# Tail blocks of the conditional linear kernel: scaling moved wholly to the Vector engine, with a new chunking of the last block and a merged weight-evacuation helper

A Trainium2 kernel in raw Bass, reviewed for correctness before it was run.

## The reference

~~~python
import numpy as np
import jax
import jax.numpy as jnp
def _softmax(x, axis=-1):
    return jax.nn.softmax(x, axis=axis)
def _gelu(x):
    return jax.nn.gelu(x, approximate=True)
def _silu(x):
    return jax.nn.silu(x)
def _sigmoid(x):
    return jax.nn.sigmoid(x)
def _layernorm(x, axis=-1, eps=1e-05):
    m = jnp.mean(x, axis=axis, keepdims=True)
    v = jnp.var(x, axis=axis, keepdims=True)
    return (x - m) / jnp.sqrt(v + eps)
def _scatter_add(tgt, idx, src, axis=0):
    return tgt.at[idx].add(src)
def _segment_sum(src, seg, n):
    return jax.ops.segment_sum(src, seg, n)
kernel_name = 'mk_cond_resid_d1_seqx_r4_12d635'
def setup_inputs(seed: int=0):
    np.random.seed(seed)
    _w = jnp.asarray
    def _rec_inputs():
        import jax
        import jax.numpy as jnp
        _rk = jax.random.key(seed)
        x = -7.109e-05 + 0.9999 * jax.random.normal(jax.random.fold_in(_rk, 1), (32, 64, 1024), jnp.float32)
        _lenS = 64 - jax.random.randint(jax.random.fold_in(_rk, 7), (32,), 0, max(1, 64 // 4) + 1, jnp.int32)
        _lenS2 = 64 - jax.random.randint(jax.random.fold_in(_rk, 8), (32,), 0, max(1, 64 // 4) + 1, jnp.int32)
        condB_scale = 0.000342416 + 0.0128191 * jax.random.normal(jax.random.fold_in(_rk, 11), (32,), jnp.float32)
        itok_Bx4096x4096_0_255 = jax.random.randint(jax.random.fold_in(_rk, 12), (32, 1024, 1024), 0, 64, jnp.int32)
        condB_wscale = jax.random.uniform(jax.random.fold_in(_rk, 13), (32,), jnp.float32, 0.0, 0.00091742)
        itok_Bx4096_0_255 = jax.random.randint(jax.random.fold_in(_rk, 15), (32, 1024), 0, 64, jnp.int32)
        condB_bscale = jax.random.uniform(jax.random.fold_in(_rk, 16), (32,), jnp.float32, 0.0, 0.000800939)
        return (x, condB_scale, itok_Bx4096x4096_0_255, condB_wscale, itok_Bx4096_0_255, condB_bscale, _lenS)
    x, condB_scale, itok_Bx4096x4096_0_255, condB_wscale, itok_Bx4096_0_255, condB_bscale, _lenS = _rec_inputs()
    def _L0_cond_setup():
        import jax, jax.numpy as jnp
        import numpy as np
        key = jax.random.key(seed)
        ks = jax.random.split(key, 10)
        N, OUT, IN = (8, 1024, 1024)
        B, S = (8, 512)
        return {'x': jax.random.normal(ks[0], (B, S, IN), dtype=jnp.float32), 'weight': jax.random.normal(ks[1], (OUT, IN), dtype=jnp.float32) * 0.02, 'bias': jax.random.normal(ks[2], (OUT,), dtype=jnp.float32) * 0.02, 'scale': jax.random.normal(ks[3], (N,), dtype=jnp.float32) * 0.01, 'wq': jax.random.randint(ks[4], (N, OUT, IN), 0, 64, dtype=jnp.int32), 'wscale': jax.random.uniform(ks[5], (N,), dtype=jnp.float32) * 0.001, 'wzp': jax.random.randint(ks[6], (N,), 0, 64, dtype=jnp.int32), 'bq': jax.random.randint(ks[7], (N, OUT), 0, 64, dtype=jnp.int32), 'bscale': jax.random.uniform(ks[8], (N,), dtype=jnp.float32) * 0.001, 'bzp': jax.random.randint(ks[9], (N,), 0, 64, dtype=jnp.int32)}
    _L0_cond_all = _L0_cond_setup()
    _L0_cond_in = {k: v for k, v in _L0_cond_all.items() if k in ('weight', 'bias')}
    del _L0_cond_all
    return {'x': x, 'condB_scale': condB_scale, 'itok_Bx4096x4096_0_255': itok_Bx4096x4096_0_255, 'condB_wscale': condB_wscale, 'itok_Bx4096_0_255': itok_Bx4096_0_255, 'condB_bscale': condB_bscale, '_lenS': _lenS, 'L0_cond_weight': _L0_cond_in['weight'], 'L0_cond_bias': _L0_cond_in['bias']}
def reference(x, condB_scale, itok_Bx4096x4096_0_255, condB_wscale, itok_Bx4096_0_255, condB_bscale, _lenS, L0_cond_weight, L0_cond_bias):
    import jax
    import jax.numpy as jnp
    def _L0_cond_ref(x, weight, bias, scale, wq, wscale, wzp, bq, bscale, bzp):
        import jax, jax.numpy as jnp
        import numpy as np
        f32 = jnp.float32
        dW = jnp.einsum('i,ijk->jk', scale * wscale, wq.astype(f32)) + jnp.dot(scale, wzp.astype(f32))
        W = weight + dW
        db = jnp.einsum('i,ij->j', scale * bscale, bq.astype(f32)) + jnp.dot(scale, bzp.astype(f32))
        b = bias + db
        return jnp.einsum('bsi,oi->bso', x, W) + b
    x = x + _L0_cond_ref(x, L0_cond_weight, L0_cond_bias, condB_scale, itok_Bx4096x4096_0_255, condB_wscale, _lenS, itok_Bx4096_0_255, condB_bscale, _lenS)
    return x
_drawn_inputs = setup_inputs
def setup_inputs(seed=0):
    import zlib
    import numpy as np
    out = dict(_drawn_inputs(seed))
    spreads = {}
    factors = {'condB_scale': 38.424,
     'condB_wscale': 200.0,
     'condB_bscale': 200.0,
     'L0_cond_weight': 200.0,
     'L0_cond_bias': 200.0}
    for name, (base, spread) in spreads.items():
        noise = np.random.default_rng([zlib.crc32(name.encode()), seed]).standard_normal(out[name].shape)
        drawn = base * np.exp(spread * noise) if base else spread * noise
        out[name] = jnp.asarray(drawn.astype(out[name].dtype))
    for name, factor in factors.items():
        out[name] = (out[name] * factor).astype(out[name].dtype)
    return out
~~~

## The kernel before

This version passed the check below.

~~~python
from contextlib import ExitStack
import concourse.bass as bass
from concourse import mybir
ALU = mybir.AluOpType
ACT = mybir.ActivationFunctionType
AX = mybir.AxisListType
F32 = mybir.dt.float32
I32 = mybir.dt.int32
P = 128
BANK = 512
RING = 8
X_TILE = 4
def cut(chunks, adapters):
    return [(k0, kc, i0, ni, na) for k0, kc, ni, na in chunks for i0 in range(0, adapters, ni)]
def cond_linear_residual(nc: bass.Bass, x, scale, wq, wscale, bq, bscale, zp, weight, bias, out):
    N, OUT, IN = wq.shape
    TOK = x.shape[0] * x.shape[1]
    KT = IN // P
    TT = TOK // P
    QT = BANK // P
    Q = TT // QT
    NB = OUT // P
    TAIL = 2
    MAIN = NB - TAIL
    EARLY = 2
    assert MAIN % 2 == 0 and TAIL == 2 and Q == 4 and N % 32 == 0 and TAIL <= EARLY
    SLOT = 2 * IN
    MAIN_CUT = [(0, IN, SLOT // IN, 0)]
    TAIL_CUTS = [
        [(0, IN // 2, 4, 0), (IN // 2, IN // 2, 4, 0)],
        [(0, IN // 2, 4, 0), (IN // 2, IN // 4, 8, 0), (3 * IN // 4, IN // 4, 4, 1)],
    ]
    HELP = N // 4
    HELP_KC = IN // 4
    MAIN_TILES = cut(MAIN_CUT, N)
    assert len(MAIN_TILES) % RING == 0
    assert all(na == 0 or (kc == HELP_KC and N // ni * na == HELP) for c in TAIL_CUTS for _, kc, ni, na in c)
    MAIN_STEPS = 1 + N
    def chunk_steps(chunks):
        ends = [1]
        for _, _, ni, na in chunks:
            ends.append(ends[-1] + N // ni * (ni - na) + 1)
        return ends[1:]
    tail_tile, tail_step, tail_chunk = [MAIN * len(MAIN_TILES)], [MAIN * MAIN_STEPS], [MAIN]
    for c in TAIL_CUTS:
        tail_tile.append(tail_tile[-1] + len(cut(c, N)))
        tail_step.append(tail_step[-1] + chunk_steps(c)[-1])
        tail_chunk.append(tail_chunk[-1] + len(c))
    assert X_TILE * IN == 2 * TT * P and 2 * OUT <= TT * P
    x_rows = x.rearrange("b s k -> (b s) k").rearrange("(p t) k -> p t k", t=TT)
    out_rows = out.rearrange("b s o -> (b s) o").rearrange("(p t) o -> p t o", t=TT)
    ctx = ExitStack()
    with ctx:
        def sb(name, shape, dt=F32):
            return ctx.enter_context(nc.sbuf_tensor(name, shape, dt))
        def sem(name):
            return ctx.enter_context(nc.semaphore(name))
        ring = sb("ring", [P, RING, SLOT], I32)
        xT = sb("xT", [P, KT, TOK])
        W = sb("W", [P, 2, IN])
        odd = sb("odd", [P, IN // 2])
        WT = sb("WT", [P, KT, P])
        yT = sb("yT", [P, 2, BANK])
        y = sb("y", [P, MAIN, Q, BANK])
        ident = sb("ident", [P, P])
        scale_all = sb("scale_all", [P, N])
        wscale_all = sb("wscale_all", [P, N])
        zp_all = sb("zp_all", [P, N], I32)
        coef = sb("coef", [P, N])
        zp_terms = sb("zp_terms", [P, N])
        zp_sum = sb("zp_sum", [P, 1])
        bscale_col = sb("bscale_col", [N, 1])
        zp_col = sb("zp_col", [N, 1], I32)
        zp_colf = sb("zp_colf", [N, 1])
        b_coef = sb("b_coef", [N + 1, 1])
        b_col = sb("b_col", [P, NB])
        b_now = sb("b_now", [P, 2])
        acc = ctx.enter_context(nc.psum_tensor("acc", [P, Q, BANK], F32))
        turn = ctx.enter_context(nc.psum_tensor("turn", [P, 2, KT * P], F32))
        tile_loaded = [sem(f"tile_loaded{s}") for s in range(RING)]
        x_loaded = sem("x_loaded")
        weight_loaded = [sem(f"weight_loaded{s}") for s in range(2)]
        coefs_loaded = sem("coefs_loaded")
        bias_loaded = sem("bias_loaded")
        ident_zeroed = sem("ident_zeroed")
        ident_ready = sem("ident_ready")
        setup = sem("setup")
        b_rows_ready = sem("b_rows_ready")
        b_done = sem("b_done")
        b_now_ready = sem("b_now_ready")
        x_turned = sem("x_turned")
        xT_ready = sem("xT_ready")
        summed = sem("summed")
        scaled_ready = sem("scaled_ready")
        scaled_added = sem("scaled_added")
        w_turned = sem("w_turned")
        WT_ready = sem("WT_ready")
        bank_done = sem("bank_done")
        yT_ready = sem("yT_ready")
        y_turned = sem("y_turned")
        banks_free = sem("banks_free")
        early_stored = sem("early_stored")
        late_stored = sem("late_stored")
        block = ctx.enter_context(nc.Block())
        xs = y[:, MAIN - 2:MAIN, :, :].rearrange("p s q n -> p (s q n)").rearrange(
            "p (t k) -> p t k", k=IN)
        bias_rows = y[0:N + 1, MAIN - 3, :, :].rearrange("p q n -> p (q n)")
        b_rows = bias_rows[:, 0:OUT]
        bq_rows = bias_rows[0:N, OUT:2 * OUT].bitcast(I32)
        def tile_view(s, kc, ni):
            return ring[:, s, 0:ni * kc].rearrange("p (i k) -> p i k", i=ni)
        scaled = y[:, (NB - 1) % MAIN, :, :].rearrange("p q n -> p (q n)")[:, 0:HELP * HELP_KC].rearrange(
            "p (i k) -> p i k", i=HELP)
        def last_step(tiles, j, tail=False):
            added_up = sum(i0 + ni == N for _, _, i0, ni, _ in tiles[:j]) if tail else 0
            return 1 + sum(ni - na for _, _, _, ni, na in tiles[:j + 1]) + added_up
        @block.sync
        def _(sp):
            def load_tile(row, tiles, j, s):
                k0, kc, i0, ni, _ = tiles[j]
                sp.dma_start(tile_view(s, kc, ni),
                             wq[i0:i0 + ni, bass.ds(row, P), k0:k0 + kc].rearrange("i p k -> p i k")
                             ).then_inc(tile_loaded[s], 16)
            def everywhere(v):
                return v.rearrange("(a n) -> a n", a=1).to_broadcast([P, N])
            def column(v):
                return v.rearrange("(n a) -> n a", a=1)
            x_every = len(MAIN_TILES) // (TT // X_TILE)
            sp.dma_start(scale_all[:, :], everywhere(scale)).then_inc(coefs_loaded, 16)
            sp.dma_start(wscale_all[:, :], everywhere(wscale)).then_inc(coefs_loaded, 16)
            sp.dma_start(zp_all[:, :], everywhere(zp)).then_inc(coefs_loaded, 16)
            sp.dma_start(W[:, 0, :], weight[0:P, :]).then_inc(weight_loaded[0], 16)
            for j in range(len(MAIN_TILES)):
                if j >= RING:
                    sp.wait_ge(summed, last_step(MAIN_TILES, j - RING))
                load_tile(0, MAIN_TILES, j, j % RING)
                if j == 0:
                    sp.dma_start(b_coef[0:N, :], column(scale)).then_inc(bias_loaded, 16)
                    sp.dma_start(bscale_col[:, :], column(bscale)).then_inc(bias_loaded, 16)
                    sp.dma_start(zp_col[:, :], column(zp)).then_inc(bias_loaded, 16)
                    sp.dma_start(bq_rows[:, :], bq).then_inc(bias_loaded, 16)
                    sp.dma_start(b_rows[N:N + 1, :], bias.rearrange("(a n) -> a n", a=1)
                                 ).then_inc(bias_loaded, 16)
                if j % x_every == x_every - 1:
                    n = j // x_every
                    if n:
                        sp.wait_ge(x_turned, n * X_TILE)
                    sp.dma_start(xs[:, :, :], x_rows[:, n * X_TILE:(n + 1) * X_TILE, :]
                                 ).then_inc(x_loaded, 16)
            sp.dma_start(W[:, 1, :], weight[P:2 * P, :]).then_inc(weight_loaded[1], 16)
            with sp.Fori(1, MAIN) as b:
                for j in range(len(MAIN_TILES)):
                    if j >= RING:
                        sp.wait_ge(summed, b * MAIN_STEPS + last_step(MAIN_TILES, j - RING))
                    else:
                        sp.wait_ge(summed, b * MAIN_STEPS - MAIN_STEPS
                                   + last_step(MAIN_TILES, len(MAIN_TILES) - RING + j))
                    load_tile(b * P, MAIN_TILES, j, j % RING)
            used = [((MAIN - 1) * MAIN_STEPS + last_step(MAIN_TILES, j), 0) for j in range(len(MAIN_TILES))]
            def store(b):
                sp.wait_ge(banks_free, Q + (b + 1) * Q)
                sp.dma_start(out_rows[:, :, b * P:(b + 1) * P],
                             y[:, b % MAIN, :, :].rearrange("p q (t o) -> p (q t) o", o=P)
                             ).then_inc(early_stored if b < EARLY else late_stored, 16)
            for b in range(EARLY):
                store(b)
            for n, chunks in enumerate(TAIL_CUTS):
                tiles = cut(chunks, N)
                for j in range(len(tiles)):
                    g = tail_tile[n] + j
                    steps, scalings = used[len(used) - RING]
                    sp.wait_ge(summed, steps)
                    if scalings:
                        sp.wait_ge(scaled_ready, scalings)
                    load_tile((MAIN + n) * P, tiles, j, g % RING)
                    used.append((tail_step[n] + last_step(tiles, j, tail=True),
                                 used[-1][1] + tiles[j][4]))
            for b in range(EARLY, NB - 1):
                store(b)
            for q in range(Q):
                sp.wait_ge(banks_free, Q + (NB - 1) * Q + q + 1)
                sp.dma_start(out_rows[:, q * QT:(q + 1) * QT, (NB - 1) * P:],
                             y[:, (NB - 1) % MAIN, q, :].rearrange("p (t o) -> p t o", o=P)
                             ).then_inc(late_stored, 16)
            sp.wait_ge(early_stored, 16 * EARLY)
            sp.wait_ge(late_stored, 16 * (NB - 1 - EARLY + Q))
        @block.gpsimd
        def _(pool):
            nc.gpsimd.memset(ident[:, :], 0.0).then_inc(ident_zeroed, 1)
            pool.wait_ge(ident_zeroed, 1)
            nc.gpsimd.affine_select(out=ident[:, :], in_=ident[:, :], compare_op=ALU.not_equal, fill=1.0,
                                    base=0, pattern=[[-1, P]], channel_multiplier=1).then_inc(ident_ready, 1)
        @block.vector
        def _(dve):
            dve.wait_ge(coefs_loaded, 3 * 16)
            nc.vector.tensor_tensor(coef[:, :], scale_all[:, :], wscale_all[:, :], ALU.mult).then_inc(setup, 1)
            nc.vector.tensor_tensor(zp_terms[:, :], scale_all[:, :], zp_all[:, :], ALU.mult).then_inc(setup, 1)
            dve.wait_ge(setup, 2)
            nc.vector.reduce_sum(zp_sum[:, :], zp_terms[:, :], axis=AX.X).then_inc(setup, 1)
            dve.wait_ge(bias_loaded, 5 * 16)
            nc.vector.memset(b_coef[N:N + 1, :], 1.0).then_inc(b_rows_ready, 1)
            nc.vector.tensor_copy(zp_colf[:, :], zp_col[:, :]).then_inc(setup, 1)
            dve.wait_ge(setup, 4)
            nc.vector.tensor_scalar(b_rows[0:N, :], bq_rows[:, :], bscale_col[:, 0:1], zp_colf[:, 0:1],
                                    ALU.mult, ALU.add).then_inc(b_rows_ready, 1)
            dve.wait_ge(ident_ready, 1)
            def sum_block(par, loads, block_index, first_step, uses, tiles):
                dve.wait_ge(weight_loaded[par], 16 * loads)
                diag = W[:, par, bass.ds(block_index * P, P)]
                nc.vector.tensor_tensor(diag, diag, ident[:, :], ALU.add).then_inc(summed, 1)
                step = 1
                for j, (k0, kc, i0, ni, _) in enumerate(tiles):
                    s, use = uses(j)
                    dve.wait_ge(tile_loaded[s], 16 * use)
                    part = W[:, par, k0:k0 + kc]
                    for i in range(ni):
                        dve.wait_ge(summed, first_step + step)
                        nc.vector.scalar_tensor_tensor(
                            out=part, in0=tile_view(s, kc, ni)[:, i, :], scalar=coef[:, i0 + i:i0 + i + 1],
                            in1=part, op0=ALU.mult, op1=ALU.add).then_inc(summed, 1)
                        step += 1
            rounds = len(MAIN_TILES) // RING
            with dve.Fori(0, MAIN // 2) as pair:
                for par in range(2):
                    b = pair * 2 + par
                    sum_block(par, pair + 1, b, b * MAIN_STEPS,
                              lambda j, b=b: (j % RING, b * rounds + (j // RING + 1)), MAIN_TILES)
            def sum_tail_block(n):
                b, tiles = MAIN + n, cut(TAIL_CUTS[n], N)
                dve.wait_ge(weight_loaded[b % 2], 16 * (b // 2 + 1))
                diag = W[:, b % 2, b * P:(b + 1) * P]
                nc.vector.tensor_tensor(diag, diag, ident[:, :], ALU.add).then_inc(summed, 1)
                step = tail_step[n] + 1
                for j, (k0, kc, i0, ni, na) in enumerate(tiles):
                    g = tail_tile[n] + j
                    dve.wait_ge(tile_loaded[g % RING], 16 * (g // RING + 1))
                    part = W[:, b % 2, k0:k0 + kc]
                    if i0 == 0:
                        done = 0
                    for i in range(i0, i0 + ni - na):
                        ints = tile_view(g % RING, kc, ni)[:, i - i0, :]
                        dve.wait_ge(summed, step - 1 if done else step)
                        if done == 1:
                            nc.vector.tensor_scalar(odd[:, 0:kc], ints, coef[:, i:i + 1], None,
                                                    ALU.mult).then_inc(summed, 1)
                        else:
                            add_to = odd[:, 0:kc] if done % 2 else part
                            nc.vector.scalar_tensor_tensor(
                                out=add_to, in0=ints, scalar=coef[:, i:i + 1], in1=add_to,
                                op0=ALU.mult, op1=ALU.add).then_inc(summed, 1)
                        step += 1
                        done += 1
                    if i0 + ni == N:
                        dve.wait_ge(summed, step)
                        nc.vector.tensor_tensor(part, part, odd[:, 0:kc], ALU.add).then_inc(summed, 1)
                        step += 1
            for n in range(TAIL):
                sum_tail_block(n)
            dve.wait_ge(early_stored, 16 * EARLY)
            for q in range(Q):
                dve.wait_ge(y_turned, (NB - 1) * Q + q + 1)
                nc.vector.tensor_copy(y[:, (NB - 1) % MAIN, q, :], acc[:, q, :]).then_inc(banks_free, 1)
        @block.tensor
        def _(pe):
            pe.wait_ge(b_rows_ready, 2)
            for n in range(NB):
                mm = nc.tensor.matmul(acc[:, 0, n:n + 1], b_rows[:, n * P:(n + 1) * P], b_coef[:, :],
                                      start=True, stop=True)
            mm.then_inc(b_done, 1)
            pe.wait_ge(ident_ready, 1)
            for t in range(TT):
                if t % X_TILE == 0:
                    pe.wait_ge(x_loaded, 16 * (t // X_TILE + 1))
                if t >= 2:
                    pe.wait_ge(xT_ready, t - 1)
                for k in range(KT):
                    mm = nc.tensor.transpose(turn[:, t % 2, k * P:(k + 1) * P],
                                             xs[:, t % X_TILE, k * P:(k + 1) * P], ident[:, :])
                mm.then_inc(x_turned, 1)
            pe.wait_ge(xT_ready, TT)
            def turn_back(q, b):
                pe.wait_ge(yT_ready, b * Q + q + 1)
                for t in range(QT):
                    mm = nc.tensor.transpose(acc[:, q, t * P:(t + 1) * P], yT[:, q % 2, t * P:(t + 1) * P],
                                             ident[:, :])
                mm.then_inc(y_turned, 1)
            def product_block(par, b, chunk_ends, first_chunk, chunks):
                helped = 0
                for c, (k0, kc, ni, na) in enumerate(chunks):
                    k_tiles = range(k0 // P, (k0 + kc) // P)
                    if na:
                        for i in range(HELP):
                            pe.wait_ge(scaled_ready, helped * HELP + i + 1)
                            for r in range(len(k_tiles)):
                                mm = nc.tensor.matmul(turn[:, 1, r * BANK:r * BANK + P],
                                                      scaled[:, i, r * P:(r + 1) * P], ident[:, :],
                                                      start=(i == 0), stop=False)
                        mm.then_inc(scaled_added, 1)
                        helped += 1
                    pe.wait_ge(summed, chunk_ends[c])
                    for r, k in enumerate(k_tiles):
                        part = W[:, par, k * P:(k + 1) * P]
                        if na:
                            mm = nc.tensor.matmul(turn[:, 1, r * BANK:r * BANK + P], part, ident[:, :],
                                                  start=False, stop=True)
                        else:
                            mm = nc.tensor.transpose(turn[:, 0, k * P:(k + 1) * P], part, ident[:, :])
                    mm.then_inc(w_turned, 1)
                    pe.wait_ge(WT_ready, first_chunk + c + 1)
                    for q in range(Q):
                        if c == 0:
                            pe.wait_ge(banks_free, b * Q + q + 1)
                        for k in k_tiles:
                            mm = nc.tensor.matmul(acc[:, q, :], WT[:, k, :], xT[:, k, q * BANK:(q + 1) * BANK],
                                                  start=(k == 0), stop=(k == KT - 1))
                        if c == len(chunks) - 1:
                            mm.then_inc(bank_done, 1)
                            if q:
                                turn_back(q - 1, b)
                turn_back(Q - 1, b)
            with pe.Fori(0, MAIN // 2) as pair:
                for par in range(2):
                    b = pair * 2 + par
                    product_block(par, b, [b * MAIN_STEPS + MAIN_STEPS], b, MAIN_CUT)
            for n, chunks in enumerate(TAIL_CUTS):
                b = MAIN + n
                product_block(b % 2, b, [tail_step[n] + e for e in chunk_steps(chunks)], tail_chunk[n], chunks)
        @block.scalar
        def _(act):
            def load_weight(row, par):
                act.dma_start(W[:, par, :], weight[bass.ds(row, P), :]).then_inc(weight_loaded[par], 16)
            act.wait_ge(b_done, 1)
            nc.scalar.copy(b_col[:, :], acc[:, 0, 0:NB]).then_inc(banks_free, Q)
            for t in range(TT):
                act.wait_ge(x_turned, t + 1)
                nc.scalar.copy(xT[:, :, t * P:(t + 1) * P],
                               turn[:, t % 2, :].rearrange("k (j p) -> k j p", p=P)).then_inc(xT_ready, 1)
            act.wait_ge(setup, 3)
            def take_chunk(k0, kc, na, chunk):
                act.wait_ge(w_turned, chunk + 1)
                if na:
                    turned = turn[:, 1, :].rearrange("k (j n) -> k j n", n=BANK)[:, 0:kc // P, 0:P]
                else:
                    turned = turn[:, 0, k0:k0 + kc].rearrange("k (j p) -> k j p", p=P)
                nc.scalar.activation(WT[:, k0 // P:(k0 + kc) // P, :], turned, ACT.Identity,
                                     bias=zp_sum[:, 0:1]).then_inc(WT_ready, 1)
            def scale_chunk(n, c, helped):
                if helped:
                    act.wait_ge(scaled_added, helped)
                done = 0
                for j, (k0, kc, i0, ni, na) in enumerate(cut(TAIL_CUTS[n], N)):
                    if k0 != TAIL_CUTS[n][c][0]:
                        continue
                    g = tail_tile[n] + j
                    act.wait_ge(tile_loaded[g % RING], 16 * (g // RING + 1))
                    for i in range(ni - na, ni):
                        nc.scalar.activation(scaled[:, done, :], tile_view(g % RING, kc, ni)[:, i, :],
                                             ACT.Identity, scale=coef[:, i0 + i:i0 + i + 1]
                                             ).then_inc(scaled_ready, 1)
                        done += 1
            def pick_bias(b, par):
                nc.scalar.copy(b_now[:, par:par + 1], b_col[:, bass.ds(b, 1)]).then_inc(b_now_ready, 1)
            def take_product(q, b, par):
                act.wait_ge(bank_done, b * Q + q + 1)
                nc.scalar.activation(yT[:, q % 2, :], acc[:, q, :], ACT.Identity,
                                     bias=b_now[:, par:par + 1]).then_inc(yT_ready, 1)
            def take_result(q, b, slot):
                act.wait_ge(y_turned, b * Q + q + 1)
                nc.scalar.copy(y[:, bass.ds(slot, 1), q, :].rearrange("p s n -> p (s n)"), acc[:, q, :]
                               ).then_inc(banks_free, 1)
            def results(par, b, slot):
                pick_bias(b, par)
                act.wait_ge(b_now_ready, b + 1)
                take_product(0, b, par)
                for q in range(1, Q):
                    take_product(q, b, par)
                    take_result(q - 1, b, slot)
                take_result(Q - 1, b, slot)
            with act.Fori(0, MAIN // 2) as pair:
                for par in range(2):
                    b = pair * 2 + par
                    take_chunk(0, IN, 0, b)
                    load_weight(b * P + 2 * P, par)
                    results(par, b, b)
            for c, (k0, kc, _, na) in enumerate(TAIL_CUTS[0]):
                take_chunk(k0, kc, na, tail_chunk[0] + c)
            act.wait_ge(early_stored, 16 * EARLY)
            results(0, MAIN, 0)
            helped = 0
            for c, (k0, kc, _, na) in enumerate(TAIL_CUTS[1]):
                if na:
                    scale_chunk(1, c, helped)
                    helped += 1
                take_chunk(k0, kc, na, tail_chunk[1] + c)
            pick_bias(NB - 1, 1)
            act.wait_ge(b_now_ready, NB)
            for q in range(Q):
                take_product(q, NB - 1, 1)
_INS = ['x', 'condB_scale', 'itok_Bx4096x4096_0_255', 'condB_wscale', 'itok_Bx4096_0_255', 'condB_bscale',
        '_lenS', 'L0_cond_weight', 'L0_cond_bias']
_OUTS = [((32, 64, 1024), 'float32')]
def kernel(**inputs):
    import numpy as _np
    import concourse.bacc as _bacc
    from concourse import mybir as _mybir
    from concourse.bass_utils import run_bass_kernel_spmd as _run
    nc = _bacc.Bacc("TRN2", target_bir_lowering=False, num_devices=1)
    arrays, args = {}, []
    for name in _INS:
        a = _np.ascontiguousarray(inputs[name])
        arrays[f"in_{name}_dram"] = a
        args.append(nc.dram_tensor(f"in_{name}_dram", a.shape, _mybir.dt.from_np(a.dtype), kind="ExternalInput").ap())
    for i, (shape, dtype) in enumerate(_OUTS):
        dt = _mybir.dt.from_np(_np.dtype(dtype))
        args.append(nc.dram_tensor(f"out_{i}_dram", shape, dt, kind="ExternalOutput").ap())
    cond_linear_residual(nc, *args)
    r = _run(nc, [arrays], core_ids=[0])
    got = tuple(r.results[0][f"out_{i}_dram"] for i in range(len(_OUTS)))
    return got[0]
~~~

## The change

The last two output blocks are cut into column chunks so that transposes and products of early chunks overlap the summing of later ones. This version drops the ScalarE and TensorE help with scaling adapters, so VectorE sums all 32 adapters of every chunk in two interleaved chains, `part` and `odd`. The last block is cut into 512, 384 and 128 columns, leaving only a short chunk after the final sum. The step bookkeeping becomes one constant, `TAIL_CHUNK_STEPS`, and `finish_block` evacuates the turned weights for main and tail blocks alike.

~~~diff
--- before.py
+++ after.py
@@ -10,9 +10,9 @@
 BANK = 512
 RING = 8
 X_TILE = 4
 def cut(chunks, adapters):
-    return [(k0, kc, i0, ni, na) for k0, kc, ni, na in chunks for i0 in range(0, adapters, ni)]
+    return [(k0, kc, i0, ni) for k0, kc, ni in chunks for i0 in range(0, adapters, ni)]
 def cond_linear_residual(nc: bass.Bass, x, scale, wq, wscale, bq, bscale, zp, weight, bias, out):
     N, OUT, IN = wq.shape
     TOK = x.shape[0] * x.shape[1]
     KT = IN // P
@@ -24,28 +24,21 @@
     MAIN = NB - TAIL
     EARLY = 2
     assert MAIN % 2 == 0 and TAIL == 2 and Q == 4 and N % 32 == 0 and TAIL <= EARLY
     SLOT = 2 * IN
-    MAIN_CUT = [(0, IN, SLOT // IN, 0)]
+    MAIN_CUT = [(0, IN, SLOT // IN)]
     TAIL_CUTS = [
-        [(0, IN // 2, 4, 0), (IN // 2, IN // 2, 4, 0)],
-        [(0, IN // 2, 4, 0), (IN // 2, IN // 4, 8, 0), (3 * IN // 4, IN // 4, 4, 1)],
+        [(0, IN // 2, 4), (IN // 2, IN // 2, 4)],
+        [(0, IN // 2, 4), (IN // 2, 3 * IN // 8, 4), (7 * IN // 8, IN // 8, 8)],
     ]
-    HELP = N // 4
-    HELP_KC = IN // 4
     MAIN_TILES = cut(MAIN_CUT, N)
     assert len(MAIN_TILES) % RING == 0
-    assert all(na == 0 or (kc == HELP_KC and N // ni * na == HELP) for c in TAIL_CUTS for _, kc, ni, na in c)
     MAIN_STEPS = 1 + N
-    def chunk_steps(chunks):
-        ends = [1]
-        for _, _, ni, na in chunks:
-            ends.append(ends[-1] + N // ni * (ni - na) + 1)
-        return ends[1:]
+    TAIL_CHUNK_STEPS = N + 1
     tail_tile, tail_step, tail_chunk = [MAIN * len(MAIN_TILES)], [MAIN * MAIN_STEPS], [MAIN]
     for c in TAIL_CUTS:
         tail_tile.append(tail_tile[-1] + len(cut(c, N)))
-        tail_step.append(tail_step[-1] + chunk_steps(c)[-1])
+        tail_step.append(tail_step[-1] + 1 + TAIL_CHUNK_STEPS * len(c))
         tail_chunk.append(tail_chunk[-1] + len(c))
     assert X_TILE * IN == 2 * TT * P and 2 * OUT <= TT * P
     x_rows = x.rearrange("b s k -> (b s) k").rearrange("(p t) k -> p t k", t=TT)
     out_rows = out.rearrange("b s o -> (b s) o").rearrange("(p t) o -> p t o", t=TT)
@@ -90,10 +83,8 @@
         b_now_ready = sem("b_now_ready")
         x_turned = sem("x_turned")
         xT_ready = sem("xT_ready")
         summed = sem("summed")
-        scaled_ready = sem("scaled_ready")
-        scaled_added = sem("scaled_added")
         w_turned = sem("w_turned")
         WT_ready = sem("WT_ready")
         bank_done = sem("bank_done")
         yT_ready = sem("yT_ready")
@@ -108,17 +99,15 @@
         b_rows = bias_rows[:, 0:OUT]
         bq_rows = bias_rows[0:N, OUT:2 * OUT].bitcast(I32)
         def tile_view(s, kc, ni):
             return ring[:, s, 0:ni * kc].rearrange("p (i k) -> p i k", i=ni)
-        scaled = y[:, (NB - 1) % MAIN, :, :].rearrange("p q n -> p (q n)")[:, 0:HELP * HELP_KC].rearrange(
-            "p (i k) -> p i k", i=HELP)
         def last_step(tiles, j, tail=False):
-            added_up = sum(i0 + ni == N for _, _, i0, ni, _ in tiles[:j]) if tail else 0
-            return 1 + sum(ni - na for _, _, _, ni, na in tiles[:j + 1]) + added_up
+            added_up = sum(i0 + ni == N for _, _, i0, ni in tiles[:j]) if tail else 0
+            return 1 + sum(ni for _, _, _, ni in tiles[:j + 1]) + added_up
         @block.sync
         def _(sp):
             def load_tile(row, tiles, j, s):
-                k0, kc, i0, ni, _ = tiles[j]
+                k0, kc, i0, ni = tiles[j]
                 sp.dma_start(tile_view(s, kc, ni),
                              wq[i0:i0 + ni, bass.ds(row, P), k0:k0 + kc].rearrange("i p k -> p i k")
                              ).then_inc(tile_loaded[s], 16)
             def everywhere(v):
@@ -155,9 +144,9 @@
                     else:
                         sp.wait_ge(summed, b * MAIN_STEPS - MAIN_STEPS
                                    + last_step(MAIN_TILES, len(MAIN_TILES) - RING + j))
                     load_tile(b * P, MAIN_TILES, j, j % RING)
-            used = [((MAIN - 1) * MAIN_STEPS + last_step(MAIN_TILES, j), 0) for j in range(len(MAIN_TILES))]
+            used = [(MAIN - 1) * MAIN_STEPS + last_step(MAIN_TILES, j) for j in range(len(MAIN_TILES))]
             def store(b):
                 sp.wait_ge(banks_free, Q + (b + 1) * Q)
                 sp.dma_start(out_rows[:, :, b * P:(b + 1) * P],
                              y[:, b % MAIN, :, :].rearrange("p q (t o) -> p (q t) o", o=P)
@@ -167,15 +156,11 @@
             for n, chunks in enumerate(TAIL_CUTS):
                 tiles = cut(chunks, N)
                 for j in range(len(tiles)):
                     g = tail_tile[n] + j
-                    steps, scalings = used[len(used) - RING]
-                    sp.wait_ge(summed, steps)
-                    if scalings:
-                        sp.wait_ge(scaled_ready, scalings)
+                    sp.wait_ge(summed, used[len(used) - RING])
                     load_tile((MAIN + n) * P, tiles, j, g % RING)
-                    used.append((tail_step[n] + last_step(tiles, j, tail=True),
-                                 used[-1][1] + tiles[j][4]))
+                    used.append(tail_step[n] + last_step(tiles, j, tail=True))
             for b in range(EARLY, NB - 1):
                 store(b)
             for q in range(Q):
                 sp.wait_ge(banks_free, Q + (NB - 1) * Q + q + 1)
@@ -208,9 +193,9 @@
                 dve.wait_ge(weight_loaded[par], 16 * loads)
                 diag = W[:, par, bass.ds(block_index * P, P)]
                 nc.vector.tensor_tensor(diag, diag, ident[:, :], ALU.add).then_inc(summed, 1)
                 step = 1
-                for j, (k0, kc, i0, ni, _) in enumerate(tiles):
+                for j, (k0, kc, i0, ni) in enumerate(tiles):
                     s, use = uses(j)
                     dve.wait_ge(tile_loaded[s], 16 * use)
                     part = W[:, par, k0:k0 + kc]
                     for i in range(ni):
@@ -230,27 +215,24 @@
                 dve.wait_ge(weight_loaded[b % 2], 16 * (b // 2 + 1))
                 diag = W[:, b % 2, b * P:(b + 1) * P]
                 nc.vector.tensor_tensor(diag, diag, ident[:, :], ALU.add).then_inc(summed, 1)
                 step = tail_step[n] + 1
-                for j, (k0, kc, i0, ni, na) in enumerate(tiles):
+                for j, (k0, kc, i0, ni) in enumerate(tiles):
                     g = tail_tile[n] + j
                     dve.wait_ge(tile_loaded[g % RING], 16 * (g // RING + 1))
                     part = W[:, b % 2, k0:k0 + kc]
-                    if i0 == 0:
-                        done = 0
-                    for i in range(i0, i0 + ni - na):
+                    for i in range(i0, i0 + ni):
                         ints = tile_view(g % RING, kc, ni)[:, i - i0, :]
-                        dve.wait_ge(summed, step - 1 if done else step)
-                        if done == 1:
+                        dve.wait_ge(summed, step - 1 if i else step)
+                        if i == 1:
                             nc.vector.tensor_scalar(odd[:, 0:kc], ints, coef[:, i:i + 1], None,
                                                     ALU.mult).then_inc(summed, 1)
                         else:
-                            add_to = odd[:, 0:kc] if done % 2 else part
+                            add_to = odd[:, 0:kc] if i % 2 else part
                             nc.vector.scalar_tensor_tensor(
                                 out=add_to, in0=ints, scalar=coef[:, i:i + 1], in1=add_to,
                                 op0=ALU.mult, op1=ALU.add).then_inc(summed, 1)
                         step += 1
-                        done += 1
                     if i0 + ni == N:
                         dve.wait_ge(summed, step)
                         nc.vector.tensor_tensor(part, part, odd[:, 0:kc], ALU.add).then_inc(summed, 1)
                         step += 1
@@ -283,29 +265,15 @@
                 for t in range(QT):
                     mm = nc.tensor.transpose(acc[:, q, t * P:(t + 1) * P], yT[:, q % 2, t * P:(t + 1) * P],
                                              ident[:, :])
                 mm.then_inc(y_turned, 1)
-            def product_block(par, b, chunk_ends, first_chunk, chunks):
-                helped = 0
-                for c, (k0, kc, ni, na) in enumerate(chunks):
+            def product_block(par, b, first_step, first_chunk, chunks, chunk_steps=N):
+                for c, (k0, kc, _) in enumerate(chunks):
+                    pe.wait_ge(summed, first_step + 1 + chunk_steps * (c + 1))
                     k_tiles = range(k0 // P, (k0 + kc) // P)
-                    if na:
-                        for i in range(HELP):
-                            pe.wait_ge(scaled_ready, helped * HELP + i + 1)
-                            for r in range(len(k_tiles)):
-                                mm = nc.tensor.matmul(turn[:, 1, r * BANK:r * BANK + P],
-                                                      scaled[:, i, r * P:(r + 1) * P], ident[:, :],
-                                                      start=(i == 0), stop=False)
-                        mm.then_inc(scaled_added, 1)
-                        helped += 1
-                    pe.wait_ge(summed, chunk_ends[c])
-                    for r, k in enumerate(k_tiles):
-                        part = W[:, par, k * P:(k + 1) * P]
-                        if na:
-                            mm = nc.tensor.matmul(turn[:, 1, r * BANK:r * BANK + P], part, ident[:, :],
-                                                  start=False, stop=True)
-                        else:
-                            mm = nc.tensor.transpose(turn[:, 0, k * P:(k + 1) * P], part, ident[:, :])
+                    for k in k_tiles:
+                        mm = nc.tensor.transpose(turn[:, 0, k * P:(k + 1) * P],
+                                                 W[:, par, k * P:(k + 1) * P], ident[:, :])
                     mm.then_inc(w_turned, 1)
                     pe.wait_ge(WT_ready, first_chunk + c + 1)
                     for q in range(Q):
                         if c == 0:
@@ -320,12 +288,13 @@
                 turn_back(Q - 1, b)
             with pe.Fori(0, MAIN // 2) as pair:
                 for par in range(2):
                     b = pair * 2 + par
-                    product_block(par, b, [b * MAIN_STEPS + MAIN_STEPS], b, MAIN_CUT)
+                    product_block(par, b, b * MAIN_STEPS, b, MAIN_CUT)
             for n, chunks in enumerate(TAIL_CUTS):
                 b = MAIN + n
-                product_block(b % 2, b, [tail_step[n] + e for e in chunk_steps(chunks)], tail_chunk[n], chunks)
+                product_block(b % 2, b, tail_step[n], tail_chunk[n], chunks,
+                              chunk_steps=TAIL_CHUNK_STEPS)
         @block.scalar
         def _(act):
             def load_weight(row, par):
                 act.dma_start(W[:, par, :], weight[bass.ds(row, P), :]).then_inc(weight_loaded[par], 16)
@@ -335,30 +304,16 @@
                 act.wait_ge(x_turned, t + 1)
                 nc.scalar.copy(xT[:, :, t * P:(t + 1) * P],
                                turn[:, t % 2, :].rearrange("k (j p) -> k j p", p=P)).then_inc(xT_ready, 1)
             act.wait_ge(setup, 3)
-            def take_chunk(k0, kc, na, chunk):
-                act.wait_ge(w_turned, chunk + 1)
-                if na:
-                    turned = turn[:, 1, :].rearrange("k (j n) -> k j n", n=BANK)[:, 0:kc // P, 0:P]
-                else:
-                    turned = turn[:, 0, k0:k0 + kc].rearrange("k (j p) -> k j p", p=P)
-                nc.scalar.activation(WT[:, k0 // P:(k0 + kc) // P, :], turned, ACT.Identity,
-                                     bias=zp_sum[:, 0:1]).then_inc(WT_ready, 1)
-            def scale_chunk(n, c, helped):
-                if helped:
-                    act.wait_ge(scaled_added, helped)
-                done = 0
-                for j, (k0, kc, i0, ni, na) in enumerate(cut(TAIL_CUTS[n], N)):
-                    if k0 != TAIL_CUTS[n][c][0]:
-                        continue
-                    g = tail_tile[n] + j
-                    act.wait_ge(tile_loaded[g % RING], 16 * (g // RING + 1))
-                    for i in range(ni - na, ni):
-                        nc.scalar.activation(scaled[:, done, :], tile_view(g % RING, kc, ni)[:, i, :],
-                                             ACT.Identity, scale=coef[:, i0 + i:i0 + i + 1]
-                                             ).then_inc(scaled_ready, 1)
-                        done += 1
+            def finish_block(par, b, first_chunk, chunks, stores):
+                for c, (k0, kc, _) in enumerate(chunks):
+                    act.wait_ge(w_turned, first_chunk + c + 1)
+                    if c == len(chunks) - 1 and stores is not None:
+                        stores()
+                    nc.scalar.activation(WT[:, k0 // P:(k0 + kc) // P, :],
+                                         turn[:, 0, k0:k0 + kc].rearrange("k (j p) -> k j p", p=P),
+                                         ACT.Identity, bias=zp_sum[:, 0:1]).then_inc(WT_ready, 1)
             def pick_bias(b, par):
                 nc.scalar.copy(b_now[:, par:par + 1], b_col[:, bass.ds(b, 1)]).then_inc(b_now_ready, 1)
             def take_product(q, b, par):
                 act.wait_ge(bank_done, b * Q + q + 1)
@@ -378,21 +333,14 @@
                 take_result(Q - 1, b, slot)
             with act.Fori(0, MAIN // 2) as pair:
                 for par in range(2):
                     b = pair * 2 + par
-                    take_chunk(0, IN, 0, b)
-                    load_weight(b * P + 2 * P, par)
+                    finish_block(par, b, b, MAIN_CUT, lambda b=b, par=par: load_weight(b * P + 2 * P, par))
                     results(par, b, b)
-            for c, (k0, kc, _, na) in enumerate(TAIL_CUTS[0]):
-                take_chunk(k0, kc, na, tail_chunk[0] + c)
+            finish_block(0, MAIN, tail_chunk[0], TAIL_CUTS[0], None)
             act.wait_ge(early_stored, 16 * EARLY)
             results(0, MAIN, 0)
-            helped = 0
-            for c, (k0, kc, _, na) in enumerate(TAIL_CUTS[1]):
-                if na:
-                    scale_chunk(1, c, helped)
-                    helped += 1
-                take_chunk(k0, kc, na, tail_chunk[1] + c)
+            finish_block(1, MAIN + 1, tail_chunk[1], TAIL_CUTS[1], None)
             pick_bias(NB - 1, 1)
             act.wait_ge(b_now_ready, NB)
             for q in range(Q):
                 take_product(q, NB - 1, 1)
~~~

## The check

The check is the build for the chip, then a run in the instruction-level simulator with its race detector on. The run must end, and the outputs must be finite and agree with the reference within bounds. The ways it can end:

A. it passes
B. a data race: two accesses to the same memory (SBUF, PSUM or DRAM) that nothing orders, a PSUM bank conflict among them
C. a semaphore race: a wait that different increments can meet, or an increment or clear that is not ordered with a wait and can change what the wait sees
D. deadlock or hang: instructions wait on each other for ever, whether the build finds the cycle, the simulator stops, or the run times out
E. NaN or inf turns up in an output or on the way
F. wrong values: finite, but they differ from the reference by more than the check allows
G. a read of memory that was never written or still holds another tile's data, or an access out of bounds
H. the build refuses the kernel: no space, an operand or instruction that the hardware rules do not allow, or a check of the builder such as low-precision accumulation
I. the chip stops the program with an error

## The review, before the run

Sizes: N=32, KT=8, NB=8, MAIN=6, Q=4, RING=8. The new tables are `tail_tile` = [96, 112, 132], `tail_step` = [198, 265, 365] and `tail_chunk` = [6, 8, 11].

**`summed` counts.** A tail block makes one diagonal add, then per chunk 32 adapter steps and one merge, so 1+33·chunks.
- PE waits `first_step + 1 + chunk_steps * (c + 1)`. In the tail this is 198+34 and 198+67, then 265+34, 265+67 and 265+100, each the chunk's merge.
- In the main loop `chunk_steps=N` gives b·33+33, as before.

**The two chains on VectorE.** `dve.wait_ge(summed, step - 1 if i else step)` leaves only the preceding instruction in flight.
- Adapter i depends on i−2, because `part` and `odd` alternate, so this suffices.
- At i=0 the full wait covers the previous chunk's merge, which reads `odd`. The i=1 `tensor_scalar` therefore overwrites `odd` safely and initialises it for each chunk.
- The merge waits for `step`. The widest kc is 512, the size of `odd`.

**Ring slots.** Tail tiles number 16 and 20, and the slot is g % 8.
- `used[len(used) - RING]` is tile g−8. For g=96 it is entry 8, tile 88.
- `last_step(..., tail=True)` adds merges only from `tiles[:j]`, which matches VectorE's order.
- VectorE is now the ring's only reader, so dropping the `scaled_ready` wait loses nothing.
- `tile_loaded` reaches 12 uses per slot in the main part, and g=96 waits for the 13th.
- Views hold 2048, 1536 or 1024 elements, all within SLOT. Load and read use the same `tile_view`.

**`turn` banks: the place of least trust.** Chunks 1 and 2 of the last block use k-tiles 4–6 and 7, both in the second bank of `turn[:, 0]`.
- The transpose of k-tile 7 could collide with ScalarE's read of `turn[:, 0, 512:896]`. The Trainium skill's PSUM page says such a collision in one bank and quadrant is an error even at disjoint columns.
- PE passes `pe.wait_ge(WT_ready, first_chunk + c + 1)` and runs chunk 1's products before it reaches chunk 2's transposes. The read has finished by then.
- No partial sum lives in that bank, so clearing written bits does no harm.

**WT.** ScalarE waits for `w_turned` 7, 8, then 9, 10, 11. Those increments follow PE's earlier products in program order, so no slice of WT is overwritten while being read. PE's `WT_ready` waits carry the same numbers.

**W reloads.** `stores()` now issues the load before the activation, but still after `act.wait_ge(w_turned, ...)`. PE has finished reading W by then, and the activation reads PSUM rather than W. `weight_loaded[par]` reaches 4·16 for blocks 6 and 7, as VectorE expects. Chunk slices of W are disjoint between PE and VectorE, and the diagonal add comes first.

**acc.** `start=(k == 0)` and `stop=(k == KT - 1)` span k-tiles 0–3, 4–6 and 7 without gap. `banks_free` is awaited at c=0 for all four banks, and `bank_done` comes only in the last chunk. The yT alternation is unchanged.

**y slots.** The scratch in slot 1 is gone. ScalarE and VectorE still wait for `early_stored` 32 before reusing slots 0 and 1. Late stores number 5+4=9, as SP waits.

**Deadlock.** ScalarE finishes `results(0, MAIN, 0)` before waiting for `w_turned` 9. From ScalarE, PE needs only those results and what precedes them to get there. SP's tail loads depend only on the early stores and on VectorE's progress. No cycle appears.

**Build.** Every unpacking matches three-field chunks or four-field tiles, and no removed name is still used. SBUF and PSUM allocations are unchanged, and there are two fewer semaphores. The size-1 middle dimension in `WT[:, 7:8, :]` is legal.

**Numerics.** All 32 adapters are still counted once in fp32. The diagonal and `zp_sum` are each added once.

Chances: A 93%, B 2%, C 1%, D 1%, E 0.5%, F 1%, G 0.5%, H 0.5%, I 0.5%.

Forecast: A.

## The result

The version passed the check.

## Why

The version passed the build, the simulator and its race detector. The counts below show why the riskiest places hold. No run with a line left out is shown, so each slip named here is reasoned and not run.

**`summed` against PE.** A tail block makes one diagonal add, then 32 adapter steps and one merge per chunk. `TAIL_CHUNK_STEPS = N + 1` matches that, and PE waits with `pe.wait_ge(summed, first_step + 1 + chunk_steps * (c + 1))`. For the last block the targets are 299, 332 and 365, which are the three merges. Had the tail call kept the default `chunk_steps=N`, PE would wait for 298, 330 and 362. It could then transpose a chunk while VectorE was still merging `odd` into it, or before.

**The `part` and `odd` chains.** Adapter i needs the result of adapter i−2. `dve.wait_ge(summed, step - 1 if i else step)` leaves only adapter i−1 unfinished, and that one writes the other buffer. A wait for `step - 2` would leave adapter i−2 possibly in flight on the same buffer. `if i == 1:` rewrites `odd` at each chunk start, so nothing carries over.

**Ring slots.** `sp.wait_ge(summed, used[len(used) - RING])` waits for the tile eight loads earlier. Its count includes merges through `added_up`. Without that term, targets for tiles after a merge would be one low (two low in the last chunk of block 7, whose targets no load waits for), and a load could overwrite integers VectorE was reading. VectorE is now the ring's only reader, so the removed `scaled_ready` wait has nothing left to guard.

**The second bank of `turn[:, 0]`.** The last two chunks of block 7 share it: k-tiles 4–6, then k-tile 7. ScalarE reads columns 512–895 for the first, and PE later writes 896–1023. `pe.wait_ge(WT_ready, first_chunk + c + 1)` makes PE wait for the read before it goes on to the next chunk. Issuing the next transposes ahead of that wait would leave nothing ordering them after the read, so both engines could be in one bank at once.

**WT.** ScalarE writes a slice only after `w_turned`. PE raises it after the previous block's products in program order, so those reads of `WT` are over. PE's `WT_ready` wait then keeps the new products from starting early.

**`weight_loaded` and W.** `load_weight` now runs before the activation, but still after `act.wait_ge(w_turned, first_chunk + c + 1)`. PE has read all of `W[:, par, :]` by then. The activation reads `turn` and `zp_sum`, not W.

**`banks_free`, raised by two engines.** ScalarE raises it to 32 and VectorE adds the last four. PE waits for 29 to 32 at chunk 0 of block 7, before any `y_turned` that VectorE needs. The two sets of increments cannot mix.

The pass does not show how close the output came to the bounds. Nor does it show whether giving all scaling to VectorE changed the run time.

## On a chip

Nothing shown ran on a chip, so timing and on-chip values stay open. The Trainium skill's PSUM page says a bank collision on the hardware is neither stalled nor arbitrated, so the chip depends on the same semaphore waits, above all `WT_ready`, that the code puts around the shared bank.

## The review in hindsight

The forecast was right. The deciding step was pairing each wait with its increments in numbers: 34, 67 and 100 steps past 265 for the last block, tile 88 behind tile 96, and thirteen uses of the slot. It also picked the bank shared by k-tiles 4–6 and 7 as the weakest place and closed it with the `WT_ready` wait.

One attribution is true but not the whole cover. The review says the full wait at i=0 "covers the previous chunk's merge" and concludes that the `tensor_scalar` therefore overwrites `odd` safely. The wait at i=1 already covers that merge on its own: it asks for every step but adapter 0. The full wait at i=0 is also not needed for the diagonal with these cuts, since the diagonals of blocks 6 and 7 lie at columns 768–895 and 896–1023, outside chunk 0.

The review lists `banks_free` waits but does not check that two engines raise that semaphore in a fixed order. The code does fix it, so the forecast was not harmed.

## What to carry to other kernels

When a change removes a helper engine, recount each semaphore that engine shared, and check that every dropped wait guarded only the work that went away. When chunk widths change, map the chunks onto PSUM banks again: two chunks in one bank on the same partitions need the reader of the first to finish before the writer of the second starts. Give merge or closing steps their own place in the step count, and check that the producer, the consumer and the buffer recycler all count them alike.
